# Dynamic depthwise convolution block followed by modulated deformable convolution

A Trainium2 kernel in raw Bass, and a series of changes to it. Each change is traced through the code, then its result is given.

The kernel takes 16 images of 64 channels through a depthwise convolution whose nine taps are computed from each image, a Mish product, a projection with residual, a normalisation and a sampled nine-point convolution. For image 0 the tensor engine does six taps with `diag` and the vector engine adds three; for later images the vector engine sums all nine in `conv2_ps`. The scalar engine supplies `exp`, `ln`, `tanh` and most PSUM copies, while patches gathered into `gat` are weighted and summed over four corners by the vector engine and transposed and multiplied by the tensor engine. The `PLAN_` tuples interleave the sampling of one image with steps of the next inside `group`. Each engine has its own instruction stream, and counting semaphores with thresholds computed from image, pair and tap order them.

## The inputs

The reference program's inputs, by name, type and shape:

~~~text
x: float32 [16, 64, 64, 64]
L0_conv_w_in: float32 [128, 64]
L0_conv_b_in: float32 [128]
L0_conv_kg_w1: float32 [128, 128]
L0_conv_kg_b1: float32 [128]
L0_conv_kg_w2: float32 [1152, 128]
L0_conv_kg_b2: float32 [1152]
L0_conv_w_out: float32 [64, 128]
L0_conv_b_out: float32 [64]
L1_conv_w_off: float32 [18, 64, 3, 3]
L1_conv_b_off: float32 [18]
L1_conv_w_mask: float32 [9, 64, 3, 3]
L1_conv_b_mask: float32 [9]
L1_conv_w_def: float32 [64, 64, 3, 3]
L1_conv_w_1x1: float32 [64, 91, 1, 1]
L1_conv_b_1x1: float32 [64]
L1_conv_bn_gamma: float32 [64]
L1_conv_bn_beta: float32 [64]
L1_conv_bn_mean: float32 [64]
L1_conv_bn_var: float32 [64]
~~~

## The kernel

This version passes the check below. Parts that the changes do not touch are left out, as marked.

~~~python
from contextlib import ExitStack
import concourse.bass as bass
from concourse import mybir
F32 = mybir.dt.float32
I32 = mybir.dt.int32
ALU = mybir.AluOpType
ACT = mybir.ActivationFunctionType
B, C, H, W = 16, 64, 64, 64
HID = 2 * C
PIX = H * W
KK = 9
CH = 512
NCH = PIX // CH
ROWS = CH // W
TILES = CH // 128
NT = PIX // 128
PW = W + 2
TR = H + 1
REC = 2 * C
OM = 41
MROW = 32
EPS = 1e-5
PE_TAPS = 6
CONV_STEPS = KK - PE_TAPS
KERNEL_STEPS = 7
CONV_SUMS = KK * NCH // 2
PAIRS = KK // 2
GROUPS = PAIRS + 1
COPIES = GROUPS + 1
PLAN_FIRST = ((2, "convolve 0"), (3, "convolve 1"), (5, "convolve 2"), (6, "exp"), (7, "ln"), (7, "x_stats"), (8, "tanh"))
PLAN_BLOCK0 = ((1, "project"), (2, "convolve 0"), (3, "convolve 1"), (4, "residual"), (5, "convolve 2"), (6, "exp"),
               (7, "ln"), (7, "x_stats"), (8, "tanh"), (8, "finish"))
PLAN_START = (
    ((2, "convolve 0"), (3, "convolve 1"), (3, "first_offsets 2"), (5, "first_offsets 3"), (5, "convolve 2"), (6, "first_pixels 1"), (6, "exp"),
     (6, "first_offsets 4"), (7, "ln"), (7, "x_stats"), (7, "first_points 2"), (8, "tanh"), (8, "first_offsets 5"), (KK, "first_pixels 2")),
    ((1, "project"), (2, "convolve 0"), (3, "convolve 1"), (3, "residual"), (3, "first_offsets 6"), (4, "first_offsets 7"), (5, "first_pixels 3"),
     (5, "convolve 2"), (6, "exp"), (6, "first_points 3"), (7, "ln"), (7, "x_stats"), (8, "tanh"), (8, "finish")),
    ((1, "project"), (2, "convolve 0"), (3, "convolve 1"), (4, "residual"), (5, "convolve 2"), (6, "exp"), (6, "first_points 4"),
     (7, "ln"), (7, "x_stats"), (8, "tanh"), (8, "finish")),
)
PLAN_NORM = ((1, "project"), (1, "x_mean"), (3, "x_var"), (4, "residual"), (4, "group_mean"), (5, "x_norm"),
             (6, "group_var"), (6, "hidden_units"), (7, "kernel_taps"), (8, "finish"), (8, "normalise"), (KK, "kernels"))
PLAN_PREPARE = (
    ((1, "last_row"), (1, "to_table 0"), (2, "offsets 0"), (3, "to_table 1"), (3, "offsets 1"),
     (4, "to_table 2"), (5, "to_pixels 0"), (5, "to_table 3"), (6, "offsets 2"),
     (7, "offsets 3"), (8, "to_table 4"), (8, "finish"), (KK, "to_pixels 1")),
    ((1, "offsets 4"), (2, "offsets 5"), (2, "to_table 5"), (3, "to_pixels 2"), (4, "offsets 6"), (4, "to_table 6"),
     (5, "offsets 7"), (6, "to_table 7"), (7, "to_pixels 3"), (8, "finish")),
    ((1, "points 0"), (2, "points 1"), (2, "next_indices"), (3, "points 2"), (4, "hidden 0"), (5, "hidden 1"),
     (6, "hidden 2"), (7, "hidden 3"), (8, "finish")),
)
def is_first(n):
    return isinstance(n, int) and n == 0
def group(b, g, plan, sample, steps):
    done = 0
    for units, step in plan:
        if units > done:
            sample(b, g, done, units)
            done = units
        name, _, number = step.partition(" ")
        if name in steps:
            steps[name](b, g, int(number or 0))
    if done < KK:
        sample(b, g, done, KK)
GN_STEPS = 7
MEAN, VAR, POOL, UNITS, KERN = 400, 401, 402, 403, 404
MATH_STEPS = 17
IDX_STEP = 11
THROTTLE = {0: 1, 2: 2, 4: 3, 6: 4, 7: 5}
REC_SLOT = 16 * NCH // 2
LAST = (TR * PW - PIX) // 2
FIRST_ROWS = 16
FIRST_GROUPS = ((0, 1), (1, 1), (2, 2), (4, 2), (6, 2))
BY_DVE = (1, 3, 5)
REC0 = 1 + len(BY_DVE)
ACT_COPIES = tuple(sum(c not in BY_DVE for c in range(n + 1)) for n in range(NCH))
def build(nc, ins, out):
    table = nc.dram_tensor("patch_table", (2 * TR, PW, REC), F32).ap()
# ... lines 79 to 81 left out
    with ExitStack() as ctx:
        def sb(name, shape, dt=F32):
            return ctx.enter_context(nc.sbuf_tensor(name, shape, dt))
        def ps(name):
            return ctx.enter_context(nc.psum_tensor(name, [128, CH], F32))
        def sem(name):
            return ctx.enter_context(nc.semaphore(name))
# ... lines 89 to 154 left out
        def stage(c):
            return gat[:, 2 + c // 2, c % 2 * CH:(c % 2 + 1) * CH]
# ... lines 157 to 160 left out
        conv2_ps = ctx.enter_context(nc.psum_tensor("conv2_ps", [128, 2 * CH], F32))
# ... lines 162 to 173 left out
        n0_done, xh_mm, xh_done = sem("n0_done"), sem("xh_mm"), sem("xh_done")
        conv, taps_mm, conv_sum = sem("conv"), sem("taps_mm"), sem("conv_sum")
        clip, mished = sem("clip"), sem("mished")
        exp_done, ln_done, tanh_done = sem("exp_done"), sem("ln_done"), sem("tanh_done")
        yo_mm, x1_done, st_done = sem("yo_mm"), sem("x1_done"), sem("st_done")
        gn_dve, gn_pe, gn_act = sem("gn_dve"), sem("gn_pe"), sem("gn_act")
        np_first, np_done = sem("np_first"), sem("np_done")
        tr_mm, rec_done, rec_dve = sem("tr_mm"), sem("rec_done"), sem("rec_dve")
        rec_out = [sem("rec_out0"), sem("rec_out1")]
        last_mm, last_rec, last_out = sem("last_mm"), sem("last_rec"), sem("last_out")
        om_mm, om_act, om_done, cat_done = sem("om_mm"), sem("om_act"), sem("om_done"), sem("cat_done")
        px_mm, px_done = sem("px_mm"), sem("px_done")
        math, first_math = sem("math"), sem("first_math")
        ixu_done = sem("ixu_done")
        gathered = [sem(f"gathered{k}") for k in range(KK)]
        wgt_done = sem("wgt_done")
        scaled, summed, tap_mm, tap_done, z_mm = sem("scaled"), sem("summed"), sem("tap_mm"), sem("tap_done"), sem("z_mm")
        zs_done, oc_done, oc_out = sem("zs_done"), sem("oc_done"), sem("oc_out")
        WEIGHTS = {
            "pair2": pair2[:, :], "vec": vec[:, :], "w_in": w_in[:, :], "kg_w1": kg_w1[:, :], "kg_w2": kg_w2[:, :, :],
            "kg_b2": kg_b2[:, :], "ident": ident[:, :],
        }
        LATE = {
            "w_out": w_out[:, :], "w_om": w_om[:, :, :], "w_def": w_def, "w_1x1a": w_1x1a[:, :], "w_cat": w_last[C:C + OM, :],
            "b_1x1": b_1x1[:, :], "grid": grid[:, :, :], "base": base[:, :],
        }
        ALL_WEIGHTS = 16 * len(WEIGHTS)
        ALL_LATE = 16 * len(LATE)
        b_in, kg_b1, b_out = vec[:, 0:1], vec[:, 1:2], vec[:, 2:3]
        b_om, gamma, beta = vec[0:OM, 3:4], vec[0:C, 4:5], vec[0:C, 5:6]
        bn_mean, bn_var = vec[0:C, 6:7], vec[0:C, 7:8]
        def span(c):
            return bass.ds(c * CH, CH)
        def steps_ps(n):
            return (tap_ps[0], tap_ps[1])[n] if isinstance(n, int) and n < 2 else tr_ps
        def hidden_ps(n, j):
            return (z_ps, tap_ps[0])[j] if isinstance(n, int) and n == 1 else (xh_ps, yo_ps)[j]
        def inner(buf, lo, hi, r0, c0):
            return buf[lo:hi, bass.ds(r0, ROWS), c0:c0 + W]
        block = ctx.enter_context(nc.Block())
        @block.sync
        def _(sp):
# ... lines 216 to 219 left out
            def load_x(n, h):
                if not is_first(n):
                    sp.wait_ge(x_in[h], n * 16)
                sp.dma_start(xb[C * h:C * h + C, n % 2, :], x[n, :, :] if isinstance(n, int) else x[bass.ds(n, 1), :, :].rearrange("o c p -> (o c) p")).then_inc(x_in[h], 16)
            def store_last(n):
                sp.wait_ge(last_rec, n + 1)
                dst = table_rows[bass.ds((n % 2) * (TR * PW) + PIX, 2 * LAST), :].rearrange("(t p) d -> p t d", p=LAST)
                sp.dma_start(dst, rec_l[:, :].rearrange("p (t d) -> p t d", t=2)).then_inc(last_out, 16)
            def store_chunk(n, c):
                sp.wait_ge(rec_done, n * NCH + (c + 2))
                dst = table_rows[bass.ds((n % 2) * (TR * PW) + c * CH, CH), :].rearrange("(t p) d -> p t d", p=128)
                sp.dma_start(dst, rec[:, c % 2, :, :]).then_inc(rec_out[c % 2], 16)
            def first_chunk(c):
                if c in BY_DVE:
                    sp.wait_ge(rec_dve, BY_DVE.index(c) + 1)
                else:
                    sp.wait_ge(rec_done, ACT_COPIES[c] + REC0)
                dst = table_rows[c * CH:(c + 1) * CH, :].rearrange("(t p) d -> p t d", p=128)
                sp.dma_start(dst, stage(c).rearrange("p (t d) -> p t d", t=TILES)).then_inc(rec_out[c % 2], 16)
            def store_out(b, g):
                sp.wait_ge(oc_done, b * NCH + g + 2)
                dst = y[b, :, span(g)] if isinstance(b, int) else y[bass.ds(b, 1), :, span(g)].rearrange("o c p -> (o c) p")
                sp.dma_start(dst, oc[:, :]).then_inc(oc_out, 16)
# ... lines 243 to 288 left out
        def _(pool):
            pool.memset(xh[:, :, :], 0.0).then_inc(cleared, 1)
            pool.memset(np1[:, :, :], 0.0).then_inc(cleared, 1)
            pool.wait_ge(border_out, 32)
# ... lines 293 to 310 left out
        def _(pe):
# ... lines 312 to 317 left out
            def warm_up(columns, times):
                for _ in range(times):
                    pe.matmul(z_ps[:, 0:columns], xb[C:, 0, 0:128], xb[C:, 0, 0:columns], start=True, stop=True)
            def x_mean(n):
                pe.wait_ge(kernel_dve, n * KERNEL_STEPS + 1)
                pe.matmul(steps_ps(n)[:, MEAN:MEAN + 1], pair2[C:, :], aggr0[C:, 0:1], start=True, stop=True).then_inc(kernel_pe, 1)
            def x_var(n):
                pe.wait_ge(kernel_dve, n * KERNEL_STEPS + 4)
                pe.matmul(steps_ps(n)[:, VAR:VAR + 1], pair2[C:, :], sq0[C:, :], start=True, stop=True).then_inc(kernel_pe, 1)
            def x_norm(n):
                pe.wait_ge(kernel_dve, n * KERNEL_STEPS + 6)
                pe.matmul(steps_ps(n)[:, POOL:POOL + 1], w_in[C:, :], dev0[C:, :], start=True, stop=True).then_inc(kernel_pe, 1)
            def hidden_units(n):
                pe.wait_ge(kernel_act, n * 3 + 2)
                pe.matmul(steps_ps(n)[:, UNITS:UNITS + 1], kg_w1[:, :], pooled[:, :], start=True, stop=True).then_inc(kernel_pe, 1)
            def kernels(n):
                pe.wait_ge(kernel_act, n * 3 + 3)
                for k in range(KK):
                    m = pe.matmul(steps_ps(n)[:, KERN + k:KERN + k + 1], kg_w2[:, k, :], hcx[:, :], start=True, stop=True)
                m.then_inc(kernel_pe, 1)
            def banks_free(n):
                pe.wait_ge(x1_done, n * NCH + 1)
                pe.wait_ge(rec_done, n * NCH + 1)
                pe.wait_ge(px_done, n * NCH + 1)
            def hidden(n, s):
                if s == 0 and n == 1:
                    pe.wait_ge(set_dve, 1)
                elif s == 0 and n > 1:
                    banks_free(n)
                for j in range(2):
                    q = n * NCH + s * 2 + j
                    pe.wait_ge(n0_done, q + 2)
                    pe.wait_ge(xh_done, q + 1)
                    pe.matmul(hidden_ps(n, j)[:, :], w_in[C:, :], n0[C:, j, :], start=True, stop=True).then_inc(xh_mm, 1)
            def taps(n, s, j, buf=0):
                if s == 0 and j == 0:
                    pe.wait_ge(xh_done, NCH + 2)
                if s > 1:
                    pe.wait_ge(mished, s * 2 + (j - 3))
                for k in range(PE_TAPS):
                    m = pe.matmul(conv_ps[buf][j][:, :], diag[:, k, :], inner(xh, 0, 128, (s * 2 + j) * ROWS + k // 3, k % 3),
                                  start=(k == 0), stop=(k == PE_TAPS - 1))
                m.then_inc(taps_mm, 1)
            def project(n, s, buf=0):
                for j in range(2):
                    q = n * NCH + s * 2 + j
                    pe.wait_ge(mished, q + 1)
                    if n == 0 and s > 0:
                        pe.wait_ge(x1_done, s * 2 + 1)
                    if n == 1 and j == 0 and s < 2:
                        pe.wait_ge(px_done, s * 2 + 7)
                    pe.matmul((xh_ps, yo_ps)[j][:, :], w_out[:, :], mish[buf][:, j, :], start=True, stop=True).then_inc(yo_mm, 1)
            def group_mean(n):
                pe.wait_ge(gn_dve, n * GN_STEPS + 1)
                pe.matmul(xh_ps[:, 0:1], pair2[:, :], aggr1[:, 0:1], start=True, stop=True).then_inc(gn_pe, 1)
            def group_var(n):
                pe.wait_ge(gn_dve, n * GN_STEPS + 4)
                pe.matmul(xh_ps[:, 1:2], pair2[:, :], sq1[:, :], start=True, stop=True).then_inc(gn_pe, 1)
            def last_row(n):
                pe.wait_ge(np_done, n * 2 + 2)
                for t in range(2):
                    m = pe.transpose(xh_ps[0:LAST, (t + 1) * REC:(t + 2) * REC], np_runs[:, PIX + t * LAST:PIX + (t + 1) * LAST], ident[:, :])
                m.then_inc(last_mm, 1)
            def to_table(n, c, kernels_of=None):
                q = n * NCH + c
                if c == 0 and kernels_of is not None:
                    pe.wait_ge(kernel_dve, kernels_of * KERNEL_STEPS + 7)
                if c == 0:
                    pe.wait_ge(np_done, n * 2 + 2)
                pe.wait_ge(rec_done, q + 1)
                for t in range(TILES):
                    m = pe.transpose(tr_ps[:, t * 128:(t + 1) * 128], np_runs[:, c * CH + t * 128:c * CH + (t + 1) * 128], ident[:, :])
                m.then_inc(tr_mm, 1)
            def first_table(c):
# ... lines 392 to 404 left out
                m.then_inc(tr_mm, 1)
            def first_offsets(c):
                if c % 2 == 0 and c >= 6:
                    pe.wait_ge(x1_done, NCH + 1 + c - 6 + 2)
                pe.wait_ge(om_act, c + 2)
                offsets(0, c, 1)
            def offsets(n, c, j, lo=0, hi=6):
                for i in range(lo, hi):
                    m = pe.matmul((om_ps, yo_ps)[j][0:OM, :], w_om[:, i, :], inner(np1, 0, 128, c * ROWS + 2 * (i // 3), i % 3),
                                  start=(i == 0), stop=(i == 5))
                if hi == 6:
                    m.then_inc(om_mm, 1)
            def to_pixels(n, s):
                pe.wait_ge(om_done, n * NCH + s * 2 + 2)
                for t in range(2 * TILES):
                    m = pe.transpose(xh_ps[:, t * OM:(t + 1) * OM], omc[:, t // TILES, t % TILES * 128:(t % TILES + 1) * 128], ident[0:OM, 0:OM])
                m.then_inc(px_mm, 2)
            def first_pixels(n, c):
                if c == 0:
                    pe.wait_ge(last_rec, n + 1)
                pe.wait_ge(om_done, n * NCH + c + 1)
                pe.wait_ge(px_done, n * NCH + c + 1)
                for t in range(TILES):
                    m = pe.transpose(xh_ps[:, t * OM:(t + 1) * OM], omc[:, c % 2, t * 128:(t + 1) * 128], ident[0:OM, 0:OM])
                m.then_inc(px_mm, 1)
            def transposes(q, p):
                pe.wait_ge(summed, q * KK + (KK + min(2 * p + 2, KK)))
                for t in range(TILES if p < PAIRS else TILES // 2):
                    m = pe.transpose(tap_ps[p % 2][:, t * 128:(t + 1) * 128], pairs[:, p, t, :] if p < PAIRS else single[:, t, :], ident[:, :])
                m.then_inc(tap_mm, 1)
            def product(b, g, p):
                q = b * NCH + g
                pe.wait_ge(tap_done, q * COPIES + (p + 3 if p < PAIRS else COPIES + 2))
                if p < PAIRS:
                    pe.matmul(z_ps[0:C, :], w_pair[:, p, :], val[:, p % 2, :], start=(p == 0), stop=False).then_inc(z_mm, 1)
                else:
                    pe.matmul(z_ps[0:C, :], w_last[:, :], cat[0:C + OM, b % 2, span(g)], start=False, stop=True).then_inc(z_mm, 1)
            def sample(b, g, lo=0, hi=KK):
                q = b * NCH + g
                for k in range(lo, hi):
                    if k % 2 == 0 and k > 0:
                        transposes(q, k // 2 - 1)
                        if k > 2:
                            product(b, g, k // 2 - 2)
                    if k == KK - 1:
                        transposes(q, PAIRS)
                        product(b, g, PAIRS - 1)
                        product(b, g, PAIRS)
# ... lines 453 to 455 left out
            x_mean(0)
            warm_up(128, 1)
            x_var(0)
            warm_up(128, 1)
            hidden(0, 0)
            x_norm(0)
            hidden(0, 1)
            hidden_units(0)
            hidden(0, 2)
            kernels(0)
            hidden(0, 3)
            pe.wait_ge(late_in, ALL_LATE)
            pe.wait_ge(diag_done, PE_TAPS)
            for s in range(NCH // 2):
                for j in range(2):
                    taps(0, s, j, s % 2)
                if s > 0:
                    project(0, s - 1, (s - 1) % 2)
            x_mean(1)
            for p in range(GROUPS):
                c0, c1 = 2 * p * C, min(2 * p + 2, KK) * C
                m = pe.matmul(tap_ps[0][0:c1 - c0, p * C:(p + 1) * C], w_def[:, c0:c1], w_1x1a[:, :], start=True, stop=True)
            m.then_inc(set_pe, 1)
            project(0, NCH // 2 - 1, 1)
            x_var(1)
            x_norm(1)
# ... lines 482 to 533 left out
        def _(act):
# ... lines 535 to 541 left out
            act.wait_ge(consts_set, 3)
            act.activation(bn_tmp[:, :], bn_var, ACT.Sqrt, bias=eps_c[0:C, :]).then_inc(set_act, 1)
            def x_var(n):
                act.wait_ge(kernel_pe, n * 5 + 2)
                act.activation(std0[:, :], steps_ps(n)[:, VAR:VAR + 1], ACT.Sqrt, bias=eps_c[:, :]).then_inc(kernel_act, 1)
            def x_norm(n):
                act.wait_ge(kernel_pe, n * 5 + 3)
                act.activation(pooled[:, :], steps_ps(n)[:, POOL:POOL + 1], ACT.Identity, bias=b_in).then_inc(kernel_act, 1)
            def hidden_units(n):
                act.wait_ge(kernel_pe, n * 5 + 4)
                act.activation(hcx[:, :], steps_ps(n)[:, UNITS:UNITS + 1], ACT.Relu, bias=kg_b1).then_inc(kernel_act, 1)
            def hidden(n, s):
                if s == 0 and n > 0:
                    if n == 1:
                        act.wait_ge(conv, NCH * CONV_STEPS + 1)
                    else:
                        act.wait_ge(conv_sum, (n - 1) * CONV_SUMS)
                for j in range(2):
                    act.wait_ge(xh_mm, n * NCH + s * 2 + (j + 3))
                    act.activation(inner(xh, 0, 128, (s * 2 + j) * ROWS + 1, 1), hidden_ps(n, j)[:, :].rearrange("p (r w) -> p r w", r=ROWS),
                                   ACT.Identity, bias=b_in).then_inc(xh_done, 1)
            def exp(n, s, buf=0):
                u = mish[buf]
                if n > 0:
                    act.wait_ge(clip, n * NCH + s * 2 + 2)
                    act.activation(u[:, :, :].rearrange("p j c -> p (j c)"), u[:, :, :].rearrange("p j c -> p (j c)"), ACT.Exp).then_inc(exp_done, 2)
                    return
                for j in range(2):
                    act.wait_ge(clip, n * NCH + s * 2 + (j + 1))
                    act.activation(u[:, j, :], u[:, j, :], ACT.Exp).then_inc(exp_done, 1)
            def ln(n, s, buf=0):
                u = mish[buf]
                if n > 0:
                    act.wait_ge(exp_done, n * NCH + s * 2 + 2)
                    act.activation(u[:, :, :].rearrange("p j c -> p (j c)"), u[:, :, :].rearrange("p j c -> p (j c)"), ACT.Ln, bias=one_c[:, :]).then_inc(ln_done, 2)
                    return
                for j in range(2):
                    act.wait_ge(exp_done, n * NCH + s * 2 + (j + 1))
                    act.activation(u[:, j, :], u[:, j, :], ACT.Ln, bias=one_c[:, :]).then_inc(ln_done, 1)
            def tanh(n, s, buf=0):
                u = mish[buf]
                if n > 0:
                    act.wait_ge(ln_done, n * NCH + s * 2 + 2)
                    act.activation(u[:, :, :].rearrange("p j c -> p (j c)"), u[:, :, :].rearrange("p j c -> p (j c)"), ACT.Tanh).then_inc(tanh_done, 2)
                    return
                for j in range(2):
                    act.wait_ge(ln_done, n * NCH + s * 2 + (j + 1))
                    act.activation(u[:, j, :], u[:, j, :], ACT.Tanh).then_inc(tanh_done, 1)
            def group_var(n):
                act.wait_ge(gn_pe, n * 2 + 2)
                act.activation(std1[:, :], xh_ps[:, 1:2], ACT.Sqrt, bias=eps_c[:, :]).then_inc(gn_act, 1)
            def normalise(n):
                act.wait_ge(gn_dve, n * GN_STEPS + 6)
                for r0, r1, done in ((0, FIRST_ROWS, np_first), (FIRST_ROWS, H, np_done)) if n == 0 else ((0, H, np_done),):
                    act.activation(np1[C:, r0:r1, 1:1 + W], xb[C:, n % 2, r0 * W:r1 * W].rearrange("p (r w) -> p r w", w=W),
                                   ACT.Identity, bias=nmean1[C:, :], scale=rinv1[C:, :]).then_inc(done, 1)
            def last_row(n):
                act.wait_ge(last_mm, n + 1)
                act.wait_ge(last_out, n * 16 + 16)
                act.activation(rec_l[:, :], xh_ps[0:LAST, REC:3 * REC], ACT.Copy).then_inc(last_rec, 1)
            def to_table(n, c):
                act.wait_ge(tr_mm, n * NCH + (c + 3))
                act.wait_ge(rec_out[c % 2], (n * (NCH // 2) + c // 2) * 16 + 16)
                act.activation(rec[:, c % 2, :, :].rearrange("p t d -> p (t d)"), tr_ps[:, :], ACT.Copy).then_inc(rec_done, 1)
            def first_table(c):
                act.wait_ge(tr_mm, c + 3)
                act.activation(stage(c), (tr_ps, z_ps)[c % 2][:, :], ACT.Copy).then_inc(rec_done, 1)
            def offsets(n, c, j):
                q = n * NCH + c
                bank = om_ps if j == 0 and (n > 0 or c == 0) else yo_ps
                act.wait_ge(om_mm, q + 1)
                if j == 0 and q > 0:
                    act.wait_ge(cat_done, q)
                act.activation(omc[0:MROW, j, :], bank[0:MROW, :], ACT.Identity, bias=b_om[0:MROW, :])
                act.activation(omc[MROW:OM, j, :], bank[MROW:OM, :], ACT.Tanh, bias=half_bom[MROW:OM, :], scale=0.5).then_inc(om_act, 1)
                act.wait_ge(om_act, q + 3)
                act.activation(omc[MROW:OM, j, :], omc[MROW:OM, j, :], ACT.Identity, bias=half_c[MROW:OM, :], scale=0.5).then_inc(om_done, 1)
            def to_pixels(n, s):
                q0 = n * NCH + s * 2
                act.wait_ge(px_mm, q0 + 4)
                act.activation(px[:, bass.ds(s * (2 * TILES), 2 * TILES), :],
                               xh_ps[:, 0:2 * TILES * OM].rearrange("p (t o) -> p t o", o=OM), ACT.Copy).then_inc(px_done, 2)
                act.activation(cat[C:C + OM, n % 2, bass.ds(s * (2 * CH), 2 * CH)], omc[:, :, :].rearrange("p j c -> p (j c)"), ACT.Copy).then_inc(cat_done, 2)
            def first_pixels(n, c):
                q = n * NCH + c
                act.wait_ge(px_mm, q + 3)
                act.activation(px[:, c * TILES:(c + 1) * TILES, :], xh_ps[:, 0:TILES * OM].rearrange("p (t o) -> p t o", o=OM), ACT.Copy).then_inc(px_done, 1)
                act.wait_ge(om_done, q + 1)
                act.activation(cat[C:C + OM, n % 2, span(c)], omc[:, c % 2, :], ACT.Copy).then_inc(cat_done, 1)
            def indices(q):
                act.activation(ixu[:, bass.ds(q % 2, 1), :, :].rearrange("p o k t -> p (o k t)"),
                               idx[:, bass.ds(q % (2 * NCH), 1), :, :].rearrange("p o k t -> p (o k t)"), ACT.Copy).then_inc(ixu_done, 1)
            def first_index(i):
                act.wait_ge(first_math, i * MATH_STEPS + IDX_STEP)
                indices(FIRST_GROUPS[i][0])
            def next_indices(n):
                act.wait_ge(math, n * MATH_STEPS + IDX_STEP)
                indices(n * NCH)
            def sample(b, g, lo=0, hi=KK, within=True):
                q = b * NCH + g
                if within and lo == 0 and q > 0:
                    for i, (g0, _) in enumerate(FIRST_GROUPS):
                        if q + 1 == g0:
                            act.wait_ge(first_math, i * MATH_STEPS + IDX_STEP)
                    indices(q + 1)
                for k in range(lo, hi):
                    if k % 2 == 0 and k > 0:
                        p = k // 2 - 1
                        act.wait_ge(tap_mm, q * GROUPS + (GROUPS + p + 1))
                        act.activation(val[:, p % 2, :], tap_ps[p % 2][:, :], ACT.Copy).then_inc(tap_done, 1)
                    if k == KK - 1:
                        act.wait_ge(tap_mm, q * GROUPS + 2 * GROUPS)
                        for h in range(2):
                            act.activation(cat[0:C, b % 2, span(g)].rearrange("p (t h x) -> p t h x", h=2, x=128)[:, :, h, :],
                                           tap_ps[PAIRS % 2][C * h:C * h + C, 0:CH // 2].rearrange("p (t x) -> p t x", x=128), ACT.Copy).then_inc(tap_done, 1)
                if hi < KK:
                    return
                act.wait_ge(z_mm, q * GROUPS + (GROUPS + 2))
                act.activation(zs[:, :], z_ps[0:C, :], ACT.Silu, bias=bn_shift[:, :], scale=bn_scale[:, :]).then_inc(zs_done, 1)
            def sample_end(b, g, lo, hi):
                sample(b, g, lo, hi, False)
# ... lines 663 to 725 left out
        def _(dve):
# ... lines 727 to 732 left out
            dve.memset(half_c[:, :], 0.5).then_inc(consts_set, 1)
            dve.memset(one_c[:, :], 1.0).then_inc(consts_set, 1)
            def hidden(n, s):
                for j in range(2):
                    q = n * NCH + s * 2 + j
                    dve.wait_ge(xh_mm, q + 1)
                    dve.tensor_scalar(n0[C:, j, :], xb[C:, n % 2, span(s * 2 + j)], mr0[C:, 0:1], mr0[C:, 1:2],
                                      ALU.subtract, ALU.mult).then_inc(n0_done, 1)
            def x_stats(n, s):
                if n == 0 and s == 0:
                    dve.wait_ge(x_first, 16)
                elif s == (2 if n == 0 else 0):
                    dve.wait_ge(x_in[1], n * 16 + 16)
                for j in range(2):
                    dve.bn_stats(stat0[C:, bass.ds(s * 2 + j, 1), :].rearrange("p o s -> p (o s)"), xb[C:, n % 2, span(s * 2 + j)]).then_inc(x_stat_done, 1)
            def x_mean(n):
                dve.wait_ge(x_stat_done, n * NCH + NCH)
                dve.bn_aggr(aggr0[C:, :], stat0[C:, :, :].rearrange("p c s -> p (c s)")).then_inc(kernel_dve, 1)
            def x_var(n):
                done = n * KERNEL_STEPS
                dve.wait_ge(kernel_pe, n * 5 + 1)
                dve.tensor_copy(mr0[C:, 0:1], steps_ps(n)[C:, MEAN:MEAN + 1]).then_inc(kernel_dve, 1)
                dve.tensor_tensor(dev0[C:, :], aggr0[C:, 0:1], steps_ps(n)[C:, MEAN:MEAN + 1], ALU.subtract).then_inc(kernel_dve, 1)
                dve.wait_ge(kernel_dve, done + 3)
                dve.scalar_tensor_tensor(sq0[C:, :], dev0[C:, :], dev0[C:, :], aggr0[C:, 1:2], ALU.mult, ALU.add).then_inc(kernel_dve, 1)
            def x_norm(n):
                done = n * KERNEL_STEPS
                dve.wait_ge(kernel_act, n * 3 + 1)
                dve.reciprocal(mr0[C:, 1:2], std0[C:, :]).then_inc(kernel_dve, 1)
                dve.wait_ge(kernel_dve, done + 5)
                dve.tensor_tensor(dev0[C:, :], dev0[C:, :], mr0[C:, 1:2], ALU.mult).then_inc(kernel_dve, 1)
            def kernels(n):
                done = n * KERNEL_STEPS
                dve.wait_ge(kernel_pe, n * 5 + 5)
                dve.tensor_tensor(kb[:, :], steps_ps(n)[:, KERN:KERN + KK], kg_b2[:, :], ALU.add).then_inc(kernel_dve, 1)
                dve.wait_ge(kernel_dve, done + 7)
                if n == 0:
                    for k in range(PE_TAPS):
                        dve.tensor_scalar(diag[:, k, :], ident[:, :], kb[:, k:k + 1], None, ALU.mult).then_inc(diag_done, 1)
            def convolve_first(s, buf):
                for k in range(PE_TAPS, KK):
                    for j in range(2):
                        acc = conv_ps[buf][j][:, :].rearrange("p (r w) -> p r w", r=ROWS)
                        src = inner(xh, 0, 128, (s * 2 + j) * ROWS + k // 3, k % 3)
                        if k == PE_TAPS:
                            dve.wait_ge(taps_mm, s * 2 + (j + 1))
                        else:
                            dve.wait_ge(conv, s * 2 * CONV_STEPS + (2 * (k - PE_TAPS) + j))
                        dve.scalar_tensor_tensor(acc, src, kb[:, k:k + 1], acc, ALU.mult, ALU.add).then_inc(conv, 1)
                for j in range(2):
                    if s > 1:
                        dve.wait_ge(yo_mm, s * 2 + (j - 1))
                    dve.wait_ge(conv, s * 2 * CONV_STEPS + (2 * CONV_STEPS + j))
                    dve.tensor_scalar(mish[buf][:, j, :], conv_ps[buf][j][:, :], 20.0, None, ALU.min).then_inc(clip, 1)
            def convolve(n, s, row):
                if s == 0 and row == 0:
                    dve.wait_ge(xh_done, n * NCH + (NCH + 2))
                if s > 0 and row == 0:
                    dve.wait_ge(mished, n * NCH + s * 2)
                done = (n - 1) * CONV_SUMS + s * KK
                acc = conv2_ps[:, :].rearrange("p (r w) -> p r w", r=2 * ROWS)
                for k in range(3 * row, 3 * row + 3):
                    src = xh[:, s * 2 * ROWS + k // 3:(s + 1) * 2 * ROWS + k // 3, k % 3:k % 3 + W]
                    if k == 0:
                        dve.tensor_scalar(acc, src, kb[:, k:k + 1], None, ALU.mult).then_inc(conv_sum, 1)
                    else:
                        dve.wait_ge(conv_sum, done + k)
                        dve.scalar_tensor_tensor(acc, src, kb[:, k:k + 1], acc, ALU.mult, ALU.add).then_inc(conv_sum, 1)
                if row == 2:
                    dve.wait_ge(conv_sum, done + KK)
                    dve.tensor_scalar(uc[:, :, :].rearrange("p j c -> p (j c)"), conv2_ps[:, :], 20.0, None, ALU.min).then_inc(clip, 2)
            def project(n, s, buf=0):
                if n > 0:
                    u = uc[:, :, :].rearrange("p j c -> p (j c)")
                    dve.wait_ge(tanh_done, n * NCH + s * 2 + 2)
                    dve.tensor_tensor(u, u, conv2_ps[:, :], ALU.mult).then_inc(mished, 2)
                    return
                for j in range(2):
                    dve.wait_ge(tanh_done, s * 2 + (j + 1))
                    dve.tensor_tensor(mish[buf][:, j, :], mish[buf][:, j, :], conv_ps[buf][j][:, :], ALU.mult).then_inc(mished, 1)
            def residual(n, s):
                if s == 0:
                    dve.wait_ge(x_in[0], n * 16 + 16)
                for j in range(2):
                    q = n * NCH + s * 2 + j
                    own = xb[:, n % 2, span(s * 2 + j)]
                    dve.wait_ge(yo_mm, q + 3)
                    dve.scalar_tensor_tensor(own, (xh_ps, yo_ps)[j][:, :], b_out, own, ALU.add, ALU.add).then_inc(x1_done, 1)
                    dve.wait_ge(x1_done, q + 2)
                    dve.bn_stats(stat1[:, bass.ds(s * 2 + j, 1), :].rearrange("p o s -> p (o s)"), own).then_inc(st_done, 1)
            def group_mean(n):
                dve.wait_ge(st_done, n * NCH + NCH)
                dve.bn_aggr(aggr1[:, :], stat1[:, :, :].rearrange("p c s -> p (c s)")).then_inc(gn_dve, 1)
            def group_var(n):
                dve.wait_ge(gn_pe, n * 2 + 1)
                dve.tensor_copy(gmean1[:, :], xh_ps[:, 0:1]).then_inc(gn_dve, 1)
                dve.tensor_tensor(dev1[:, :], aggr1[:, 0:1], xh_ps[:, 0:1], ALU.subtract).then_inc(gn_dve, 1)
                dve.wait_ge(gn_dve, n * GN_STEPS + 3)
                dve.scalar_tensor_tensor(sq1[:, :], dev1[:, :], dev1[:, :], aggr1[:, 1:2], ALU.mult, ALU.add).then_inc(gn_dve, 1)
            def normalise(n):
                dve.wait_ge(gn_act, n + 1)
                dve.reciprocal(rinv1[:, :], std1[:, :]).then_inc(gn_dve, 1)
                dve.wait_ge(gn_dve, n * GN_STEPS + 5)
                dve.scalar_tensor_tensor(nmean1[:, :], gmean1[:, :], -1.0, rinv1[:, :], ALU.mult, ALU.mult).then_inc(gn_dve, 1)
                dve.tensor_copy(rstd1, rinv1[:, :]).then_inc(gn_dve, 1)
                dve.wait_ge(gn_dve, n * GN_STEPS + 7)
                for r0, r1, done in ((0, FIRST_ROWS, np_first), (FIRST_ROWS, H, np_done)) if n == 0 else ((0, H, np_done),):
                    dve.scalar_tensor_tensor(np1[0:C, 1 + r0:1 + r1, 1:1 + W],
                                             xb[0:C, n % 2, r0 * W:r1 * W].rearrange("p (r w) -> p r w", w=W), gmean1[0:C, :],
                                             rstd1[0:C, :].unsqueeze(2).to_broadcast([C, r1 - r0, W]), ALU.subtract, ALU.mult).then_inc(done, 1)
            def first_table(c):
                dve.wait_ge(tr_mm, c + 3)
                dve.tensor_copy(stage(c), (tr_ps, z_ps)[c % 2][:, :]).then_inc(rec_dve, 1)
            def points_of(n, part, counter, before, g0, groups):
                def then(i, inst):
                    inst.then_inc(counter, 1)
                    dve.wait_ge(counter, before + i)
# ... lines 850 to 867 left out
                if part == 2:
# ... lines 869 to 871 left out
                    for d in range(4):
                        then(14 + d, dve.tensor_tensor(
                            wgt[:, slots, :, :, d].rearrange("p g k t -> p g t k"),
                            wx[d // 2][:, tiles, KK:2 * KK].rearrange("p (g t) k -> p g t k", g=groups),
                            wy[d % 2][:, tiles, 0:KK].rearrange("p (g t) k -> p g t k", g=groups), ALU.mult))
            def points(n, part):
                points_of(n, part, math, n * MATH_STEPS, 0, NCH)
            def first_points(i):
                g0, groups = FIRST_GROUPS[i]
                for part in range(3):
                    points_of(0, part, first_math, i * MATH_STEPS, g0, groups)
            def slot(q, k):
                return KK if k == KK - 1 and q % 2 == 1 else k
            def add_corners(q, k):
                p, half = k // 2, k % 2
                total = pairs[:, p, :, half * C:half * C + C] if p < PAIRS else single[:, :, :].rearrange("p t (h c) -> p (t h) c", h=2)
                dve.wait_ge(scaled, q * KK + (k + 1))
                dve.tensor_reduce(total, gat[:, slot(q, k), :].rearrange("p (t d c) -> p t c d", t=TILES, d=4),
                                  mybir.AxisListType.X, ALU.add).then_inc(summed, 1)
            def sample(b, g, lo=0, hi=KK):
                q = b * NCH + g
                if lo == 0:
                    if g == 0:
                        dve.wait_ge(math, b * MATH_STEPS + MATH_STEPS)
                    dve.tensor_copy(wgt_ps[:, 0:KK * TILES * 4], wgt[:, bass.ds(q % (2 * NCH), 1), :, :, :].rearrange("p o k t d -> p (o k t d)")).then_inc(wgt_done, 1)
                    dve.wait_ge(wgt_done, q + 1)
                for k in range(lo, hi):
                    patch = gat[:, slot(q, k), :].rearrange("p (n c) -> p n c", c=C)
                    wk = wgt_ps[:, k * TILES * 4:(k + 1) * TILES * 4]
                    dve.wait_ge(gathered[k], q * (16 * TILES) + 16 * TILES)
                    dve.tensor_tensor(patch, patch, wk.unsqueeze(2).to_broadcast([128, TILES * 4, C]), ALU.mult).then_inc(scaled, 1)
                    if k > 0:
                        add_corners(q, k - 1)
                    if k == KK - 1:
                        add_corners(q, k)
            def finish(b, g):
                q = b * NCH + g
                dve.wait_ge(zs_done, q + 2)
                dve.wait_ge(oc_out, q * 16 + 16)
                dve.tensor_tensor(oc[:, :], zs[:, :], xb[0:C, b % 2, span(g)], ALU.add).then_inc(oc_done, 1)
            for s in range(NCH // 2):
                x_stats(0, s)
            x_mean(0)
            x_var(0)
            x_norm(0)
            for s in range(NCH // 2):
                hidden(0, s)
            kernels(0)
            for s in range(NCH // 2):
                if s > 0:
                    project(0, s - 1, (s - 1) % 2)
                convolve_first(s, s % 2)
                if s > 0:
                    residual(0, s - 1)
                x_stats(1, s)
            x_mean(1)
            project(0, NCH // 2 - 1, 1)
            step = [0]
            chain = set_chain
            def then(inst):
                step[0] += 1
                inst.then_inc(chain, 1)
                dve.wait_ge(chain, step[0])
            dve.wait_ge(late_in, ALL_LATE)
# ... lines 936 to 994 left out
def kernel(**inputs):
# ... lines 996 to 998 left out
    def get(name):
        return np.asarray(inputs[name])
# ... lines 1001 to 1010 left out
    arrays["base"] = np.tile((np.arange(B) % 2 * (TR * PW) + PW + 1).astype(np.float32), (128, 1))
    arrays["w_in"] = np.ascontiguousarray(np.tile(get("L0_conv_w_in").T, (2, 1)))
    arrays["w_out"] = np.tile(get("L0_conv_w_out").T, (1, 2))
# ... lines 1014 to 1043 left out
    ins = {n: nc.dram_tensor("in_" + n, a.shape, mybir.dt.from_np(a.dtype), kind="ExternalInput").ap()
           for n, a in arrays.items()}
    out = nc.dram_tensor("out_0", (B, C, H, W), F32, kind="ExternalOutput").ap()
# ... lines 1047 to 1050 left out
~~~

## The check

Each version is built for the chip and then run in the instruction-level simulator with its race detector on. The run must end, and the outputs must be finite and agree with the reference within bounds. A version can fail by a data race (a PSUM bank conflict among them), a semaphore race, a deadlock, NaN or inf, wrong values, a read of memory that it has not written, or a refusal by the build. The simulator fills memory that was never written with NaN and refuses most reads of bytes that still belong to an earlier tile.

## Change 1, to the kernel above

~~~diff
--- before.py
+++ after.py
@@ -187,6 +187,7 @@
         ixu_done = sem("ixu_done")
         gathered = [sem(f"gathered{k}") for k in range(KK)]
         wgt_done = sem("wgt_done")
+        halved = sem("halved")
         scaled, summed, tap_mm, tap_done, z_mm = sem("scaled"), sem("summed"), sem("tap_mm"), sem("tap_done"), sem("z_mm")
         zs_done, oc_done, oc_out = sem("zs_done"), sem("oc_done"), sem("oc_out")
         WEIGHTS = {
@@ -886,8 +887,10 @@
                 p, half = k // 2, k % 2
                 total = pairs[:, p, :, half * C:half * C + C] if p < PAIRS else single[:, :, :].rearrange("p t (h c) -> p (t h) c", h=2)
                 dve.wait_ge(scaled, q * KK + (k + 1))
-                dve.tensor_reduce(total, gat[:, slot(q, k), :].rearrange("p (t d c) -> p t c d", t=TILES, d=4),
-                                  mybir.AxisListType.X, ALU.add).then_inc(summed, 1)
+                corners = gat[:, slot(q, k), :].rearrange("p (t x) -> p t x", t=TILES)
+                dve.tensor_tensor(corners[:, :, 0:REC], corners[:, :, 0:REC], corners[:, :, REC:2 * REC], ALU.add).then_inc(halved, 1)
+                dve.wait_ge(halved, q * KK + (k + 1))
+                dve.tensor_tensor(total, corners[:, :, 0:C], corners[:, :, C:REC], ALU.add).then_inc(summed, 1)
             def sample(b, g, lo=0, hi=KK):
                 q = b * NCH + g
                 if lo == 0:
~~~

The change replaces the `tensor_reduce` in `add_corners` by an in-place add of two halves of each `gat` record, counted on a new semaphore `halved`, and a second add into `total`. Two things are to be checked: whether the slices of `corners` pair the four corners as the old view did, and whether `halved` and `summed` order both adds against each other and the slot's reuse.

A slot of `gat` holds 4 × 4 × 64 = 1024 values, which the old view split into t, d and c. The new view keeps t and leaves x = 256, so corner d occupies columns 64d to 64d + 63. `REC` is 128: `0:REC` holds corners 0 and 1, `REC:2 * REC` corners 2 and 3. The first add forms d0+d2 and d1+d3, and the second adds `0:C` to `C:REC`, taking each corner once into a [128, 4, 64] result, the shape of both forms of `total`. The in-place output names exactly its first input's elements; the second input lies in other columns.

The first add follows the wait on `scaled` for the multiply that weighted the slot in place. `add_corners` runs nine times per group, k from 0 to 8, so `halved` at `q * KK + (k + 1)` names this very add, and the second add waits for it. `summed` is raised by the second add alone, the slot's last reader here, still nine times per group. A waiter such as `transposes` therefore has both adds behind it.

Verdict: it passes the check.

Result: the version passed the check.

## Change 2, to the kernel above

~~~diff
--- before.py
+++ after.py
@@ -27,15 +27,15 @@
 PAIRS = KK // 2
 GROUPS = PAIRS + 1
 COPIES = GROUPS + 1
-PLAN_FIRST = ((2, "convolve 0"), (3, "convolve 1"), (5, "convolve 2"), (6, "exp"), (7, "ln"), (7, "x_stats"), (8, "tanh"))
-PLAN_BLOCK0 = ((1, "project"), (2, "convolve 0"), (3, "convolve 1"), (4, "residual"), (5, "convolve 2"), (6, "exp"),
+PLAN_FIRST = ((1, "convolve 0"), (3, "convolve 1"), (5, "convolve 2"), (6, "exp"), (7, "ln"), (7, "x_stats"), (8, "tanh"))
+PLAN_BLOCK0 = ((1, "project"), (1, "convolve 0"), (3, "convolve 1"), (4, "residual"), (5, "convolve 2"), (6, "exp"),
                (7, "ln"), (7, "x_stats"), (8, "tanh"), (8, "finish"))
 PLAN_START = (
-    ((2, "convolve 0"), (3, "convolve 1"), (3, "first_offsets 2"), (5, "first_offsets 3"), (5, "convolve 2"), (6, "first_pixels 1"), (6, "exp"),
+    ((1, "convolve 0"), (3, "convolve 1"), (3, "first_offsets 2"), (5, "first_offsets 3"), (5, "convolve 2"), (6, "first_pixels 1"), (6, "exp"),
      (6, "first_offsets 4"), (7, "ln"), (7, "x_stats"), (7, "first_points 2"), (8, "tanh"), (8, "first_offsets 5"), (KK, "first_pixels 2")),
-    ((1, "project"), (2, "convolve 0"), (3, "convolve 1"), (3, "residual"), (3, "first_offsets 6"), (4, "first_offsets 7"), (5, "first_pixels 3"),
+    ((1, "project"), (1, "convolve 0"), (3, "convolve 1"), (3, "residual"), (3, "first_offsets 6"), (4, "first_offsets 7"), (5, "first_pixels 3"),
      (5, "convolve 2"), (6, "exp"), (6, "first_points 3"), (7, "ln"), (7, "x_stats"), (8, "tanh"), (8, "finish")),
-    ((1, "project"), (2, "convolve 0"), (3, "convolve 1"), (4, "residual"), (5, "convolve 2"), (6, "exp"), (6, "first_points 4"),
+    ((1, "project"), (1, "convolve 0"), (3, "convolve 1"), (4, "residual"), (5, "convolve 2"), (6, "exp"), (6, "first_points 4"),
      (7, "ln"), (7, "x_stats"), (8, "tanh"), (8, "finish")),
 )
 PLAN_NORM = ((1, "project"), (1, "x_mean"), (3, "x_var"), (4, "residual"), (4, "group_mean"), (5, "x_norm"),
@@ -787,8 +787,6 @@
             def convolve(n, s, row):
                 if s == 0 and row == 0:
                     dve.wait_ge(xh_done, n * NCH + (NCH + 2))
-                if s > 0 and row == 0:
-                    dve.wait_ge(mished, n * NCH + s * 2)
                 done = (n - 1) * CONV_SUMS + s * KK
                 acc = conv2_ps[:, :].rearrange("p (r w) -> p r w", r=2 * ROWS)
                 for k in range(3 * row, 3 * row + 3):
~~~

The change moves "convolve 0" one unit earlier in five plans and drops the wait on `mished` before row 0 of `convolve`. Two things are to be checked: whether `project`'s read of `conv2_ps` is complete before the next `convolve` overwrites it, and whether the remaining waits on `xh_done` and `conv_sum` can be met and suffice at the new place.

For images after the first, `project` runs `dve.tensor_tensor(u, u, conv2_ps[:, :], ALU.mult).then_inc(mished, 2)`, which reads all 1024 columns of `conv2_ps`. In `PLAN_BLOCK0` and two plans of `PLAN_START`, "project" and "convolve 0" now share unit 1. `group` calls `sample` before a step only when `units > done`, so nothing stands between them. With s > 0, the next vector instruction is tap 0, `dve.tensor_scalar(acc, src, kb[:, k:k + 1], None, ALU.mult)`, which overwrites those 1024 columns. The deleted wait asked for `n * NCH + s * 2`, precisely the `mished` count after pair s - 1. Queue order does not replace it: the Trainium skill's VectorE page calls the DRAIN a start-to-start gap, not a data-visibility fence. The write is unordered against the read.

The `xh_done` wait stands only at `s == 0`, so it is absent here. The `conv_sum` waits begin at k = 1 with `done + 1`; tap 0's own increment meets that one, so it comes after the overwrite and counts only sums. Neither covers the read in `project`: a data race on `conv2_ps`.

Verdict: it fails with a data race.

Result: the version failed with a data race.

~~~text
RaceCondition: Single-core race (core 0)
WRITE(conv2_ps) without proper synchronization with prior op READ(conv2_ps) which is DVE instruction #216, but this WRITE is only synchronized with DVE instructions through #214.
Prior Instruction I-27172 : DVE TensorTensor out=[dt.float32@uc_set:[[1024, 128], [1, 1024]]] in=[dt.float32@uc_set:[[1024, 128], [1, 1024]], dt.float32@conv2_ps_set:[[1024, 128], [1, 1024]]] op=AluOpType.mult  update:S[mished]+=2
[cut]
~~~

## Change 3, to the kernel above

~~~diff
--- before.py
+++ after.py
@@ -766,49 +766,29 @@
                 dve.wait_ge(kernel_pe, n * 5 + 5)
                 dve.tensor_tensor(kb[:, :], steps_ps(n)[:, KERN:KERN + KK], kg_b2[:, :], ALU.add).then_inc(kernel_dve, 1)
                 dve.wait_ge(kernel_dve, done + 7)
-                if n == 0:
-                    for k in range(PE_TAPS):
-                        dve.tensor_scalar(diag[:, k, :], ident[:, :], kb[:, k:k + 1], None, ALU.mult).then_inc(diag_done, 1)
-            def convolve_first(s, buf):
-                for k in range(PE_TAPS, KK):
+                for k in range(PE_TAPS):
+                    dve.tensor_scalar(diag[:, k, :], ident[:, :], kb[:, k:k + 1], None, ALU.mult).then_inc(kernel_dve, 1)
+            def convolve(n, s, row, buf=0):
+                q0 = n * NCH + s * 2
+                for k in range(3 * row, 3 * row + 3):
                     for j in range(2):
                         acc = conv_ps[buf][j][:, :].rearrange("p (r w) -> p r w", r=ROWS)
                         src = inner(xh, 0, 128, (s * 2 + j) * ROWS + k // 3, k % 3)
                         if k == PE_TAPS:
-                            dve.wait_ge(taps_mm, s * 2 + (j + 1))
+                            dve.wait_ge(taps_mm, q0 + (j + 1))
                         else:
-                            dve.wait_ge(conv, s * 2 * CONV_STEPS + (2 * (k - PE_TAPS) + j))
+                            dve.wait_ge(conv, q0 * CONV_STEPS + (2 * (k - PE_TAPS) + j))
                         dve.scalar_tensor_tensor(acc, src, kb[:, k:k + 1], acc, ALU.mult, ALU.add).then_inc(conv, 1)
-                for j in range(2):
-                    if s > 1:
+                if row < 2:
+                    return
+                for j in range(2):
+                    if n == 0 and s > 1:
                         dve.wait_ge(yo_mm, s * 2 + (j - 1))
-                    dve.wait_ge(conv, s * 2 * CONV_STEPS + (2 * CONV_STEPS + j))
+                    dve.wait_ge(conv, q0 * CONV_STEPS + (2 * CONV_STEPS + j))
                     dve.tensor_scalar(mish[buf][:, j, :], conv_ps[buf][j][:, :], 20.0, None, ALU.min).then_inc(clip, 1)
-            def convolve(n, s, row):
-                if s == 0 and row == 0:
-                    dve.wait_ge(xh_done, n * NCH + (NCH + 2))
-                if s > 0 and row == 0:
-                    dve.wait_ge(mished, n * NCH + s * 2)
-                done = (n - 1) * CONV_SUMS + s * KK
-                acc = conv2_ps[:, :].rearrange("p (r w) -> p r w", r=2 * ROWS)
-                for k in range(3 * row, 3 * row + 3):
-                    src = xh[:, s * 2 * ROWS + k // 3:(s + 1) * 2 * ROWS + k // 3, k % 3:k % 3 + W]
-                    if k == 0:
-                        dve.tensor_scalar(acc, src, kb[:, k:k + 1], None, ALU.mult).then_inc(conv_sum, 1)
-                    else:
-                        dve.wait_ge(conv_sum, done + k)
-                        dve.scalar_tensor_tensor(acc, src, kb[:, k:k + 1], acc, ALU.mult, ALU.add).then_inc(conv_sum, 1)
-                if row == 2:
-                    dve.wait_ge(conv_sum, done + KK)
-                    dve.tensor_scalar(uc[:, :, :].rearrange("p j c -> p (j c)"), conv2_ps[:, :], 20.0, None, ALU.min).then_inc(clip, 2)
             def project(n, s, buf=0):
-                if n > 0:
-                    u = uc[:, :, :].rearrange("p j c -> p (j c)")
-                    dve.wait_ge(tanh_done, n * NCH + s * 2 + 2)
-                    dve.tensor_tensor(u, u, conv2_ps[:, :], ALU.mult).then_inc(mished, 2)
-                    return
-                for j in range(2):
-                    dve.wait_ge(tanh_done, s * 2 + (j + 1))
+                for j in range(2):
+                    dve.wait_ge(tanh_done, n * NCH + s * 2 + (j + 1))
                     dve.tensor_tensor(mish[buf][:, j, :], mish[buf][:, j, :], conv_ps[buf][j][:, :], ALU.mult).then_inc(mished, 1)
             def residual(n, s):
                 if s == 0:
@@ -920,7 +900,7 @@
             for s in range(NCH // 2):
                 if s > 0:
                     project(0, s - 1, (s - 1) % 2)
-                convolve_first(s, s % 2)
+                convolve(0, s, 2, s % 2)
                 if s > 0:
                     residual(0, s - 1)
                 x_stats(1, s)
~~~

The change merges `convolve_first` and `convolve` into one function on `conv_ps` and `mish`, and builds `diag` for every image, counting it on `kernel_dve`. Two things are to be checked: whether every wait on `kernel_dve`, `diag_done` and `conv_sum` matches the increments that remain, and whether `conv_ps` holds each of the nine taps once before the clip in images after the first.

Before the first taps the tensor engine executes `pe.wait_ge(diag_done, PE_TAPS)`, a threshold of 6. The six increments it counted hung on the `diag` writes in `kernels`, and those now carry `.then_inc(kernel_dve, 1)`. `diag_done` stays at 0 and the tensor engine stops. `taps(0, 0, 0, 0)` lies behind that wait, so `taps_mm` stays at 0; `convolve(0, 0, 2, 0)` waits at k = 6 for `taps_mm` at 1, so the vector engine stops before any `clip`; `exp` waits for `clip` at 1, so the scalar engine stops too. No engine can release another: a deadlock.

Further faults lie in later images. `kernel_dve` gains 13 per image against thresholds in steps of 7, and `hidden` for n = 2 waits for `conv_sum` at 36, whose increments are deleted. In `convolve`, rows 0 and 1 add taps 0 to 5 onto `acc` with no instruction that starts it afresh, and `conv` gains 18 per pair against `q0 * CONV_STEPS`, which advances 6. The `diag_done` wait is reached first, because it stands in image 0 before any tap.

Verdict: it deadlocks.

Result: the version deadlocked.

~~~text
DeadlockException: Deadlock detected!
simulate(): machine quiescent with 29 timeline(s) still parked — deadlock:
  core 0 I-15404: parked on SemWait { wait: SyncWait { sync_type: semaphore, id: 112, ant_name: Some("diag_done"), wait_mode: sem_ge_imm, wait_value: Some(6), wait_reg: None }, receive_overhead_ns: 12 }
  core 0 I-22795: parked on SemWait { wait: SyncWait { sync_type: semaphore, id: 123, ant_name: Some("clip"), wait_mode: sem_ge_imm, wait_value: Some(1), wait_reg: None }, receive_overhead_ns: 8 }
  core 0 I-22797: parked on DeviceAcquire { device: Engine { engine: Activation, component: WAIT_STAGE }, role: OTHER, parts: DeviceParts { mask: 65535, mode: 0 } }
  core 0 I-22799: parked on DeviceAcquire { device: Engine { engine: Activation, component: WAIT_STAGE }, role: OTHER, parts: DeviceParts { mask: 65535, mode: 0 } }
[cut]
~~~

## Change 4, on top of change 1

~~~diff
--- before.py
+++ after.py
@@ -352,8 +352,8 @@
                     pe.matmul(hidden_ps(n, j)[:, :], w_in[C:, :], n0[C:, j, :], start=True, stop=True).then_inc(xh_mm, 1)
             def taps(n, s, j, buf=0):
                 if s == 0 and j == 0:
-                    pe.wait_ge(xh_done, NCH + 2)
-                if s > 1:
+                    pe.wait_ge(xh_done, n * NCH + (NCH + 2))
+                if n == 0 and s > 1:
                     pe.wait_ge(mished, s * 2 + (j - 3))
                 for k in range(PE_TAPS):
                     m = pe.matmul(conv_ps[buf][j][:, :], diag[:, k, :], inner(xh, 0, 128, (s * 2 + j) * ROWS + k // 3, k % 3),
@@ -466,7 +466,7 @@
             kernels(0)
             hidden(0, 3)
             pe.wait_ge(late_in, ALL_LATE)
-            pe.wait_ge(diag_done, PE_TAPS)
+            pe.wait_ge(kernel_dve, KERNEL_STEPS)
             for s in range(NCH // 2):
                 for j in range(2):
                     taps(0, s, j, s % 2)
~~~

The change makes the `xh_done` wait in `taps` depend on `n`, limits its `mished` wait to image 0, and has the tensor engine wait on `kernel_dve` instead of `diag_done` before the first taps. Two things are to be checked: whether `xh` and `conv_ps` are ready at every call of `taps`, and whether `kernel_dve` at `KERNEL_STEPS` implies that all `PE_TAPS` slices of `diag` are written.

The printed calls are `taps(0, s, j, s % 2)`. With n = 0, `n * NCH + (NCH + 2)` is 10, the value of `NCH + 2`, and `n == 0 and s > 1` equals `s > 1`. The `mished` threshold `s * 2 + (j - 3)` is the count after `project` has read the same half of pair s - 2, which used the same buffer. For these calls `xh` and `conv_ps` are guarded as in the version it starts from.

On the vector engine `kernel_dve` rises once in `x_mean`, three times in `x_var`, twice in `x_norm` and once in `kernels`, at the write of `kb`: that is the seventh. Only then, after `dve.wait_ge(kernel_dve, done + 7)`, do six `tensor_scalar` instructions write `diag`, and they increment `diag_done`. The tensor engine's threshold of 7 is therefore reached before slice 0 is written. `xh_done` at 10 adds nothing, since the vector engine's part in it, `hidden(0, s)`, precedes `kernels(0)`. The first tap's matmul reads `diag[:, 0, :]` with nothing ordering it after the write: a data race on `diag`.

Verdict: it fails with a data race.

Result: the version failed with a data race.

~~~text
RaceCondition: Single-core race (core 0)
READ(diag) without proper synchronization with prior op WRITE(diag) which is DVE instruction #27, but this READ is only synchronized with DVE instructions through #26.
Prior Instruction I-26794 : DVE TensorScalarPtr wait:S[kernel_dve]>=7 out=[dt.float32@diag_set:[[768, 128], [1, 128]]] in=[dt.float32@ident_set:[[128, 128], [1, 128]], dt.float32@kb_set:[[9, 128], [1, 1]]] op0=AluOpType.mult reverse0=False op1=AluOpType.bypass reverse1=False apply_transpose=False is_tensor_scalar_addr=False is_scalar_tensor_tensor=False is_tensor_tensor_scan=False negate_second_output=False  update:S[diag_done]++1
[cut]
~~~
